# A change to a kernel

A Trainium2 kernel in raw Bass for eight cores. Each change is traced through the code before it is run; then its result is given, and at the end why.

## The inputs

The reference program's inputs, by name, type and shape, before any split over the cores:

~~~text
x: float32 [32, 512, 512]
cond_1024: float32 [32, 512]
mask_BxS_bk0: bool [32, 512]
L0_cond_ada_w: float32 [512, 1536]
L0_cond_ada_b: float32 [1536]
L0_cond_ssm_w1: float32 [512, 512]
L0_cond_ssm_b1: float32 [512]
L0_cond_ssm_w2: float32 [512, 512]
L0_cond_ssm_b2: float32 [512]
L0_cond_bwd_w1: float32 [512, 512]
L0_cond_bwd_b1: float32 [512]
L0_cond_bwd_w2: float32 [512, 512]
L0_cond_bwd_b2: float32 [512]
L0_cond_ffada_w: float32 [512, 1536]
L0_cond_ffada_b: float32 [1536]
L0_cond_ff_w1: float32 [512, 1024]
L0_cond_ff_b1: float32 [1024]
L0_cond_ff_w2: float32 [1024, 512]
L0_cond_ff_b2: float32 [512]
~~~

## The kernel

This version passes the check below. Parts that the changes do not touch are left out, as marked.

~~~python
from contextlib import ExitStack
import concourse.bass as bass
from concourse import mybir
F32 = mybir.dt.float32
BF16 = mybir.dt.bfloat16
F32R = mybir.dt.float32r
U32 = mybir.dt.uint32
I32 = mybir.dt.int32
ALU = mybir.AluOpType
ACT = mybir.ActivationFunctionType
AX = mybir.AxisListType
CORES = 8
P = 128
EPS = 1e-6
# ... lines 15 to 21 stand in the diff
    K = D // P
    J = 4
    W = J * P
    N = C // J
    LAST = N - 1
    PER = P // B
    HID = ff_w1.shape[1]
    M = HID // P
    HALF = M // 2
    G = 3
    SLOTS = G * P
    GROUP = [min(P, CAP - P * g) for g in range(G)]
    RING = 3
    NOT_MASKED = float(4 * T)
    TURN_AFTER = [2, 3, 4, 5]
    LATE_TURN_AFTER = [3, 4, 5, 6]
# ... lines 38 to 40 left out
    with ctx:
        def sb(name, shape, dt=F32):
            return ctx.enter_context(nc.sbuf_tensor(name, shape, dt))
        def sem(name):
            return ctx.enter_context(nc.semaphore(name))
# ... lines 46 to 50 left out
        y_hi, y_lo = sb("y_hi", [P, K, W], F32R), sb("y_lo", [P, K, W], F32R)
        whole = sb("whole", [P, 2, W])
        xhat = sb("xhat", [P, J, D])
# ... lines 54 to 56 left out
        scale_a, shift_a, gate_a, b2_a = [table_a[:, i, :] for i in range(4)]
        gate_b, gate_b2 = [table_b[:, i, :] for i in range(2)]
        scaleT, shiftT = sb("scaleT", [P, K, B]), sb("shiftT", [P, K, B])
# ... lines 60 to 71 left out
        upto, before, ones = halves[:, 0:P], halves[:, P:2 * P], halves[:, 2 * P:3 * P]
# ... lines 73 to 75 left out
        stat_all = sb("stat_all", [P, P, 2, J])
# ... lines 77 to 80 left out
        mask_u8 = sb("mask_u8", [P, C], mask.dtype)
# ... lines 82 to 92 left out
        stats, mean_var = sb("stats", [P, J, 6]), sb("mean_var", [P, J, 2])
        var_eps, minus_half = sb("var_eps", [P, J]), sb("minus_half", [P, J])
        stat = sb("stat", [P, 2, J])
        rstd = stat[:, 1, :]
        ps_o = [ctx.enter_context(nc.psum_tensor(f"ps_o{j}", [P, 512], F32)) for j in range(J)]
        ps_h = [ctx.enter_context(nc.psum_tensor(f"ps_h{i}", [P, 512], F32)) for i in range(2)]
        ps_x = [ctx.enter_context(nc.psum_tensor(f"ps_x{i}", [P, 512], F32)) for i in range(2)]
# ... lines 100 to 102 left out
        stat_d = nc.dram_tensor("stat_rows", [P, 2 * J], F32).ap()
# ... lines 104 to 106 left out
        mask_in, cond_in, rows_in, columns_in, b2_in, ff_b2_in = (
            sem("mask_in"), sem("cond_in"), sem("rows_in"), sem("columns_in"), sem("b2_in"), sem("ff_b2_in"))
# ... lines 109 to 114 left out
        xa_in, norm_stored = sem("xa_in"), sem("norm_stored")
# ... lines 116 to 122 left out
        first_done, kept, mods_done, tables_ready, gate_b2_ready, b2_summed = (
            sem("first_done"), sem("kept"), sem("mods_done"), sem("tables_ready"), sem("gate_b2_ready"),
# ... lines 125 to 127 left out
        ring_hi_ready, ring_lo_ready, ring_used = sem("ring_hi_ready"), sem("ring_lo_ready"), sem("ring_used")
        dve_step, waited = sem("dve_step"), sem("waited")
        mask_ready, totals_ps, totals_ready, ranks_ps, col_hot_ready, found_ps, tok_ready = (
            sem("mask_ready"), sem("totals_ps"), sem("totals_ready"), sem("ranks_ps"), sem("col_hot_ready"),
            sem("found_ps"), sem("tok_ready"))
        counts_ready, over_ready, over_zeroed, over_gated = (
            sem("counts_ready"), sem("over_ready"), sem("over_zeroed"), sem("over_gated"))
        again, again_raw, again_hi, again_lo, again_in, again_stored = (
# ... lines 136 to 143 stand in the diff
        class Pipe:
            def __init__(self, tag):
                self.stats_done = sem(f"{tag}_stats_done")
                self.mean_done = sem(f"{tag}_mean_done")
                self.var_ready = sem(f"{tag}_var_ready")
                self.rstd_ready = sem(f"{tag}_rstd_ready")
                self.scaled = sem(f"{tag}_scaled")
                self.xhat_ready = sem(f"{tag}_xhat_ready")
                self.x_turned = sem(f"{tag}_x_turned")
                self.shifted = sem(f"{tag}_shifted")
                self.y_hi_ready = sem(f"{tag}_y_hi_ready")
                self.y_lo_ready = sem(f"{tag}_y_lo_ready")
# ... lines 156 to 168 left out
        def x_tile(t):
            return x_sb[:, J * (t % 2):J * (t % 2) + J, :]
# ... lines 171 to 173 left out
        def to_all(vec):
            return vec.rearrange("(o d) -> o d", o=1).to_broadcast([P, vec.shape[0]])
        def to_rows(vec):
            return vec.rearrange("(o d) -> o d", o=1).to_broadcast([B, vec.shape[0]])
# ... lines 178 to 192 left out
        xa, xc, over, ssm_rows = raw[:, 2, :, :], raw[:, 2, 0:G, :], raw[:, 3, :, :], raw[:, 0, 0:G, :]
        thirds = [x_tile(1), xhat[:, :, :], raw[:, 0, :, :], raw[:, 1, :, :]]
        tables = [gate_b, scale_a, shift_a, gate_a]
        third_banks = [ps_o[0], ps_o[1], ps_x[0], ps_x[1]]
        @block.sync
        def _(sp):
            sp.dma_start(mask_u8[:, :], mask.rearrange("b s -> (b s)").rearrange("(p c) -> p c", c=C)
# ... lines 200 to 202 left out
            for i in range(4):
                c, k = (1, 0)[i // 2], K // 2 * (i % 2)
                sp.dma_start(early[:, i // 2, k:k + K // 2, :], third(ffada_w, c)[:, k:k + K // 2, :]
                             ).then_inc(early_in[i], DMA)
            def w1_columns(w):
                return w.rearrange("(k p) n -> p k n", p=P)
            def w2_rows(w):
                return w.rearrange("(m p) n -> p m n", p=P)
            for i in range(2):
                sp.dma_start(raw[:, 0, :, 2 * P * i:2 * P * i + 2 * P],
                             w1_columns(ff_w1[:, 2 * P * i:2 * P * i + 2 * P])).then_inc(w1_in[i], DMA)
            sp.dma_start(raw[:, 1, :, :], w1_columns(ff_w1[:, D:HID])).then_inc(w1_in[2], DMA)
            sp.dma_start(raw[:, 2, :, :], w2_rows(ff_w2[0:D, :])).then_inc(w2_in[0], DMA)
# ... lines 216 to 221 stand in the diff
                sp.dma_start(to[0:B, :], to_rows(vec)).then_inc(rows_in, DMA)
            def load_third(i, w, c):
                sp.dma_start(thirds[i], third(w, c)).then_inc(third_in[i], DMA)
            load_third(0, ffada_w, 2)
            sp.wait_ge(b.x_turned, K)
            load_third(1, ada_w, 1)
            sp.wait_ge(w1_lo_ready, HALF)
            load_third(2, ada_w, 0)
            sp.wait_ge(w1_lo_ready, M)
            load_third(3, ada_w, 2)
            sp.dma_start(b2_a, to_all(ssm_b2)).then_inc(b2_in, DMA)
            sp.dma_start(gate_b2, to_all(bwd_b2)).then_inc(b2_in, DMA)
# ... lines 234 to 239 stand in the diff
            sp.wait_ge(b2_summed, 1)
            sp.dma_start(gate_b2, to_all(ff_b2)).then_inc(ff_b2_in, DMA)
            sp.wait_ge(parts_done, 5)
# ... lines 243 to 267 stand in the diff
            sp.wait_ge(out_stored[1], DMA)
            load_x(3)
            for g in range(G):
                sp.wait_ge(a.out_ready, g + 1)
                sp.dma_start(ssm_d[P * g:P * g + GROUP[g], :], ssm_rows[0:GROUP[g], g, :]).then_inc(rows_stored, DMA)
            masked = outside(sp)
            store_out(2)
            for j in range(J - 1):
                sp.wait_ge(b.out_ready, J * LAST + j + 1)
                sp.dma_start(out_cols[:, J * LAST + j, :], x_tile(LAST)[:, j, :]).then_inc(out_stored[LAST], DMA)
            for i, (_, part) in enumerate(last_halves):
                sp.wait_ge(b.out_ready, C + i)
                sp.dma_start(out_cols[:, C - 1, part], x_tile(LAST)[:, J - 1, part]).then_inc(out_stored[LAST], DMA)
# ... lines 281 to 283 left out
            with sp.If(masked > CAP):
                all_stored()
                sp.sem_inc(again, 1)
                for r, (first, second) in enumerate((((ssm_w1, bwd_w1), (ssm_w2, bwd_w2)),
                                                     ((ff_w1[:, 0:D], ff_w1[:, D:HID]),
                                                      (ff_w2[0:D, :], ff_w2[D:HID, :])))):
# ... lines 290 to 295 left out
                    for t in range(N):
# ... lines 297 to 300 left out
                        sp.dma_start(x_tile(0), of[:, J * t:J * t + J, :]).then_inc(again_in, DMA)
                        sp.wait_ge(g_.out_ready, J * s + J)
                        to = out_cols if r else mid_cols
                        sp.dma_start(to[:, J * t:J * t + J, :], x_tile(0)).then_inc(again_stored, DMA)
# ... lines 305 to 307 left out
        def _(pool):
# ... lines 309 to 322 left out
            def power(pipe, t):
                for i, (first, end) in enumerate(((0, J - 1), (J - 1, J))):
                    pool.wait_ge(pipe.var_ready, 2 * t + i + 1)
                    nc.gpsimd.tensor_tensor(out=rstd[:, first:end], in0=var_eps[:, first:end],
                                            in1=minus_half[:, first:end], op=ALU.pow).then_inc(pipe.rstd_ready, 1)
            power(b, 0)
            for m in range(M):
                pool.wait_ge(w1_hi_ready, m + 1)
                nc.gpsimd.tensor_tensor(w1_cut(w1_lo, m), raw_w1(m), w1_cut(w1_hi, m).bitcast(F32), ALU.subtract
                                        ).then_inc(w1_lo_ready, 1)
            for m in range(M):
                pool.wait_ge(w2_hi_ready, m + 1)
                nc.gpsimd.tensor_tensor(w2_lo[:, m, :], raw_w2(m), w2_hi[:, m, :].bitcast(F32), ALU.subtract
                                        ).then_inc(w2_lo_ready, 1)
            pool.wait_ge(b2_in, 2 * DMA)
# ... lines 338 to 343 stand in the diff
            for g in range(G):
                nc.gpsimd.indirect_dma_start(
                    out=xc[0:GROUP[g], g, :], out_offset=None, in_=norm_d,
                    in_offset=bass.IndirectOffsetOnAxis(ap=tok_no[0:GROUP[g], g:g + 1], axis=0)
                ).then_inc(xc_in[g], DMA)
            power(b, 2)
            for i in range(2 * M):
                pool.wait_ge(ring_hi_ready, i + 1)
                if i < M:
                    to, cut = ring_w1(ring_lo, i), ring_w1(ring_hi, i)
                else:
                    to, cut = ring_lo[:, i % RING, :], ring_hi[:, i % RING, :]
                nc.gpsimd.tensor_tensor(to, ring_raw(i), cut.bitcast(F32), ALU.subtract).then_inc(ring_lo_ready, 1)
# ... lines 357 to 371 left out
        def _(act):
# ... lines 373 to 376 left out
            with nc.allow_non_contiguous_dma(reason="rows of 512 bytes"):
                for vec in (ff_b1, ssm_b1, bwd_b1, ffada_b[D:2 * D], ffada_b[0:D]):
# ... lines 379 to 384 left out
            def cut(to, of):
                return nc.scalar.activation(to, of, ACT.Copy)
            def cut_w1(m):
                cut(w1_cut(w1_hi, m), raw_w1(m)).then_inc(w1_hi_ready, 1)
            def cut_w2(m):
                act.wait_ge(w2_in[m // HALF], DMA)
                cut(w2_hi[:, m, :], raw_w2(m)).then_inc(w2_hi_ready, 1)
            def cut_input(pipe, ready, t, banks=(0, 1, 0, 1), of=ps_x, width=W, chunks=range(K)):
                for k in chunks:
                    act.wait_ge(ready, K * t + k + 1)
                    cut(y_hi[:, k, 0:width], of[banks[k]][:, 0:width]).then_inc(pipe.y_hi_ready, 1)
# ... lines 396 to 406 left out
            for i in range(2):
                act.wait_ge(parts_done, i + 1)
                for part in (slice(0, D // 2), slice(D // 2, D)):
                    cut(whole[:, i, part], ps_x[i][:, part]).then_inc(parts_ready, 1)
            act.wait_ge(w1_in[0], DMA)
            cut_w1(0)
            cut_input(b, b.shifted, 0, range(K), ps_o, W, (0,))
            cut_w1(1)
            cut_input(b, b.shifted, 0, range(K), ps_o, W, range(1, K))
# ... lines 416 to 423 left out
                        cut_w1(HALF + i)
                    elif i < HALF + M:
                        cut_w2(i - HALF)
            cut_hidden(b, 0, b1_b, ACT.Gelu_apprx_tanh, W, cut_weights)
            for i in range(4):
                act.wait_ge(mods_done, i + 1)
                if tables[i] is scale_a:
                    last = nc.scalar.activation(tables[i], third_banks[i][:, :], ACT.Identity, bias=one[:, 0:1])
# ... lines 432 to 438 stand in the diff
                act.wait_ge(ssm_in[i // HALF], DMA)
                if i < RING:
                    act.wait_ge(tok_ready, 1)
                elif i - RING < M:
                    act.wait_ge(a.h_summed, i - RING + 1)
                else:
                    act.wait_ge(ring_used, i - RING - M + 1)
                to = ring_w1(ring_hi, i) if i < M else ring_hi[:, i % RING, :]
                cut(to, ring_raw(i)).then_inc(ring_hi_ready, 1)
            for i in range(RING):
                cut_ring(i)
            cut_input(a, a.x_turned, 0, (0, 1, 0, 1), ps_x, CAP)
# ... lines 451 to 455 left out
            for k in range(K):
                act.wait_ge(b.shifted, K * 2 + k + 1)
                cut(y_hi[:, k, :], xhat[:, k, :]).then_inc(b.y_hi_ready, 1)
# ... lines 459 to 461 left out
            act.wait_ge(b.y_lo_ready, 3 * K)
            for f in range(K // 2):
                cut(xhat[:, f, 0:CAP], ps_o[f][:, 0:CAP]).then_inc(so_copied, 1)
            for t in (2, 3):
                cut_hidden(b, t, b1_b, ACT.Gelu_apprx_tanh)
                if t < LAST:
                    cut_input(b, b.shifted, t + 1)
            masked = outside(act)
            with act.If(masked > CAP):
                act.wait_ge(again, 1)
                for r in range(2):
# ... lines 473 to 475 left out
                    for m in range(M):
                        cut(w1_cut(w1_hi, m), raw_w1(m)).then_inc(again_hi, 1)
                    for m in range(M):
                        cut(w2_hi[:, m, :], raw_w2(m)).then_inc(again_hi, 1)
                    for t in range(N):
                        if r:
                            cut_input(g_, g_.shifted, t)
                        else:
                            cut_input(g_, g_.x_turned, t)
# ... lines 485 to 487 left out
        def _(dve):
# ... lines 489 to 495 left out
            def measure(pipe, t, tokens, arrived=None):
                def variance(first, end):
                    dve.wait_ge(pipe.mean_done, J * t + end)
                    nc.vector.tensor_scalar(var_eps[:, first:end], mean_var[:, first:end, 1], EPS, None, ALU.add
                                            ).then_inc(pipe.var_ready, 1)
                for j in range(J + 1):
                    if j < J:
                        if arrived:
                            dve.wait_ge(arrived[j], DMA)
                        nc.vector.bn_stats(stats[:, j, :], tokens[:, j, :]).then_inc(pipe.stats_done, 1)
                    if j:
                        dve.wait_ge(pipe.stats_done, J * t + j)
                        nc.vector.bn_aggr(mean_var[:, j - 1, :], stats[:, j - 1, :]).then_inc(pipe.mean_done, 1)
                    if j == J - 1:
                        variance(0, j)
                    if j == J:
                        variance(j - 1, j)
            def scale(pipe, t, tokens, to, by, columns=range(J)):
                dve.wait_ge(pipe.mean_done, J * t + J)
                for j in columns:
                    nc.vector.scalar_tensor_tensor(out=to[:, j, :], in0=tokens[:, j, :], scalar=mean_var[:, j, 0:1],
                                                   in1=by, op0=ALU.subtract, op1=ALU.mult).then_inc(pipe.scaled, 1)
            def normal(pipe, t, to, plus):
                for j in range(J):
                    dve.wait_ge(pipe.rstd_ready, 2 * t + 1 + (j == J - 1))
                    dve.wait_ge(pipe.scaled, J * t + j + 1)
                    nc.vector.scalar_tensor_tensor(out=to[:, j, :], in0=to[:, j, :], scalar=rstd[:, j:j + 1],
                                                   in1=plus, op0=ALU.mult, op1=ALU.add).then_inc(pipe.xhat_ready, 1)
            def centre(pipe, t, tokens):
                dve.wait_ge(pipe.mean_done, J * t + J)
                for j in range(J):
                    dve.wait_ge(pipe.rstd_ready, 2 * t + 1 + (j == J - 1))
                    nc.vector.tensor_scalar(xhat[:, j, :], tokens[:, j, :], mean_var[:, j, 0:1], rstd[:, j:j + 1],
                                            ALU.subtract, ALU.mult).then_inc(pipe.xhat_ready, 1)
            def with_stat(i, op):
                whole_tile = xhat[:, :, :].rearrange("n k (j p) -> n k j p", j=J)
                by = stat_all[:, :, i:i + 1, :].rearrange("n p o j -> n o j p").to_broadcast([P, K, J, P])
                return nc.vector.tensor_tensor(whole_tile, whole_tile, by, op)
            def by_token(bank):
                return bank[:, :].rearrange("p (j b q) -> p j b q", j=J, b=B)
            def to_tokens(table):
                return table.rearrange("p (o b u) -> p o b u", o=1, u=1).to_broadcast([P, J, B, PER])
            def modulate(pipe, t, k, bank, by, turned):
                dve.wait_ge(pipe.x_turned, K * turned + k + 1)
                nc.vector.tensor_tensor(by_token(bank), by_token(bank), to_tokens(by), ALU.mult).then_inc(pipe.scaled, 1)
            def add_shift(pipe, t, k, bank, plus):
                dve.wait_ge(pipe.scaled, K * t + k + 1)
                nc.vector.tensor_tensor(by_token(bank), by_token(bank), to_tokens(plus), ALU.add).then_inc(pipe.shifted, 1)
            def chunk_input(pipe, t, k, turned):
                modulate(pipe, t, k, ps_x[k % 2], scaleT[:, k, :], turned)
                add_shift(pipe, t, k, ps_x[k % 2], shiftT[:, k, :])
            def low_input(pipe, t, banks=(0, 1, 0, 1), of=ps_x, width=W, chunks=range(K)):
                for k in chunks:
                    dve.wait_ge(pipe.y_hi_ready, K * t + k + 1)
# ... lines 550 to 555 stand in the diff
                    nc.vector.tensor_tensor(h_lo[:, m, 0:width], whole[:, m % 2, 0:width],
                                            h_hi[:, m, 0:width].bitcast(F32), ALU.subtract
                                            ).then_inc(pipe.h_lo_ready, 1)
                    between(m)
            def find_1():
                dve.wait_ge(mask_in, DMA)
                dve.wait_ge(consts_set, 5)
                nc.vector.tensor_copy(mask_bf[:, :], mask_u8[:, :]).then_inc(mask_ready, 1)
                link(nc.vector.tensor_copy(mask_f[:, :], mask_u8[:, :]))
                nc.vector.tensor_scalar(unmasked[:, :], mask_f[:, C - J:C], -NOT_MASKED, NOT_MASKED, ALU.mult, ALU.add)
# ... lines 566 to 570 left out
            def find_2():
# ... lines 572 to 576 left out
                nc.vector.scalar_tensor_tensor(out=counts[0:1, 0:1], in0=other_count[:, :], scalar=float(T),
                                               in1=last_count[:, :], op0=ALU.mult, op1=ALU.add
                                               ).then_inc(counts_ready, 1)
            def find_3():
# ... lines 581 to 584 left out
                nc.vector.tensor_tensor(edges[:, 0:1], edges[:, 1:2], col_total[:, :], ALU.subtract)
                link(nc.vector.tensor_scalar(in_col, slot_no, edges[:, 1:2], None, ALU.is_lt))
                nc.vector.scalar_tensor_tensor(out=col_hot, in0=slot_no, scalar=edges[:, 0:1], in1=in_col,
                                               op0=ALU.is_ge, op1=ALU.mult).then_inc(col_hot_ready, 1)
                nc.vector.tensor_tensor(over_no[:, :], ps_h[1][:, 3 * P:3 * P + J], unmasked[:, :], ALU.add
                                        ).then_inc(over_ready, 1)
            def find_4():
# ... lines 592 to 594 left out
                link(nc.vector.tensor_tensor(upto_slot, found[:, :, 0:P - 1], slots.to_broadcast([P, G, P - 1]),
                                             ALU.is_le))
                link(nc.vector.tensor_reduce(place[:, :], upto_slot, AX.X, ALU.add))
                nc.vector.scalar_tensor_tensor(out=tok_no[:, :], in0=place[:, :], scalar=float(J),
                                               in1=found[:, :, P - 1], op0=ALU.mult, op1=ALU.add
# ... lines 600 to 608 left out
            measure(b, 0, x_tile(0), [x0_in[j // 2] for j in range(J)])
            centre(b, 0, x_tile(0))
# ... lines 611 to 615 left out
            def keep(i, table, bank, bias, plus, first, end):
                dve.wait_ge(first_done, i + 1)
                bias = bias[:, first:end].rearrange("p (k o) -> p k o", o=1).to_broadcast([P, end - first, B])
# ... lines 619 to 623 left out
            keep(0, scaleT, ps_o[K - 1], scale_col, 1.0, 0, K)
            for k in range(K - 1):
                modulate(b, 0, k, ps_o[k], scaleT[:, k, :], 0)
            keep(1, shiftT, ps_h[1], shift_col, 0.0, 0, 1)
            add_shift(b, 0, 0, ps_o[0], shiftT[:, 0, :])
            keep(2, shiftT, ps_x[1], shift_col, 0.0, 1, K)
            add_shift(b, 0, 1, ps_o[1], shiftT[:, 1, :])
            modulate(b, 0, K - 1, ps_o[K - 1], scaleT[:, K - 1, :], 0)
            for k in range(2, K):
                add_shift(b, 0, k, ps_o[k], shiftT[:, k, :])
            low_input(b, 0, range(K), ps_o)
            def between_0(m):
                if m == 1:
                    find_4()
                if m == 2:
                    dve.wait_ge(pick_ready, 1)
                    nc.vector.tensor_copy(spread[:, :].rearrange("p (b q) -> p b q", q=PER),
                                          pick[:, :].rearrange("p (b o) -> p b o", o=1).to_broadcast([P, B, PER])
                                          ).then_inc(spread_ready, 1)
            def based(t):
                nc.vector.tensor_tensor(x_tile(t), x_tile(t), table_b[:, 1:2, :].to_broadcast([P, J, D]), ALU.add
                                        ).then_inc(b.biased, 1)
            def gate_sub(t, j, summed, part=slice(0, D)):
                nc.vector.tensor_tensor(summed, summed, gate_b[:, part], ALU.mult).then_inc(b.gated, 1)
            def add_sub(t, j, summed, part=slice(0, D), more=0):
                dve.wait_ge(b.gated, J * t + j + 1 + more)
                to = x_tile(t)[:, j, part]
# ... lines 651 to 657 left out
                    add_sub(t, j, ps_o[j][:, :])
            low_hidden(b, 0, between_0)
            dve.wait_ge(rows_in, 4 * DMA)
            dve.wait_ge(b.h_lo_ready, M)
            for i in range(4):
                dve.wait_ge(parts_done, 3 + i)
                if i >= 2:
                    dve.wait_ge(mods_done, i - 1)
# ... lines 666 to 689 stand in the diff
            def between_1(m):
                if m == 0:
                    gate_sub(0, 0, ps_o[0][:, :])
                    gate_sub(0, 1, ps_o[1][:, :])
                    add_sub(0, 0, ps_o[0][:, :])
                if m == 1:
                    add_sub(0, 1, ps_o[1][:, :])
                    gate_sub(0, 2, ps_o[2][:, :])
                    gate_sub(0, 3, ps_o[3][:, :])
                if m == 2:
                    add_sub(0, 2, ps_o[2][:, :])
                    add_sub(0, 3, ps_o[3][:, :])
            low_hidden(b, 1, between_1)
# ... lines 703 to 722 stand in the diff
                if m in GATE_AFTER:
                    gate_sub(1, GATE_AFTER.index(m), ps_o[GATE_AFTER.index(m)][:, :])
# ... lines 725 to 733 stand in the diff
                nc.vector.tensor_copy(xhat[:, f, 0:CAP], ps_o[f][:, 0:CAP]).then_inc(so_copied, 1)
            def ssm_row(g):
                n = GROUP[g]
                dve.wait_ge(so_turned, g + 1)
                nc.vector.tensor_tensor(ssm_rows[0:n, g, :], ps_o[g][0:n, :], b2_a[0:n, :], ALU.add
                                        ).then_inc(a.out_ready, 1)
            def gate_over(j):
                dve.wait_ge(over_in[j], DMA)
                nc.vector.tensor_tensor(over[:, j, :], over[:, j, :], gate_a, ALU.mult).then_inc(over_gated, 1)
            def add_over(j):
                dve.wait_ge(over_gated, j + 1)
                to = x_tile(3)[:, j, :]
                nc.vector.tensor_tensor(to, to, over[:, j, :], ALU.add).then_inc(x3_fixed, 1)
            def between_2(m):
# ... lines 748 to 759 left out
                if m == 6:
                    gate_over(3)
                    add_over(2)
                    add_over(3)
                if m == 7:
                    dve.wait_ge(x3_fixed, J)
                    measure(b, 3, x_tile(3))
            low_hidden(b, 2, between_2)
# ... lines 768 to 774 stand in the diff
            based(3)
            dve.wait_ge(b.biased, N)
            for j in range(J - 1):
                dve.wait_ge(b.o_summed, N + j)
                gate_sub(LAST, j, ps_o[j][:, :])
                add_sub(LAST, j, ps_o[j][:, :])
            for i, (bank, part) in enumerate(last_halves):
                dve.wait_ge(b.o_summed, N + J - 1 + i)
# ... lines 783 to 785 left out
            with dve.If(masked > CAP):
                dve.wait_ge(again, 1)
                for r in range(2):
                    for m in range(M):
                        dve.wait_ge(again_hi, 2 * M * r + m + 1)
                        nc.vector.tensor_tensor(w1_cut(w1_lo, m), raw_w1(m), w1_cut(w1_hi, m).bitcast(F32),
                                                ALU.subtract).then_inc(again_lo, 1)
                    for m in range(M):
                        dve.wait_ge(again_hi, 2 * M * r + M + m + 1)
                        nc.vector.tensor_tensor(w2_lo[:, m, :], raw_w2(m), w2_hi[:, m, :].bitcast(F32),
                                                ALU.subtract).then_inc(again_lo, 1)
                    for t in range(N):
                        s = N * r + t
                        tokens = x_tile(0)
                        dve.wait_ge(again_in, DMA * (s + 1))
                        measure(g_, s, tokens)
                        if r:
                            centre(g_, s, tokens)
                        else:
                            scale(g_, s, tokens, xhat, scale_a)
                            normal(g_, s, xhat, shift_a)
                        for k in range(K):
                            if r:
                                chunk_input(g_, s, k, s)
                            low_input(g_, s, chunks=(k,))
                        low_hidden(g_, s)
                        if r:
                            nc.vector.tensor_tensor(tokens, tokens, table_b[:, 1:2, :].to_broadcast([P, J, D]), ALU.add
# ... lines 814 to 816 left out
                        for j in range(J):
                            if r:
                                nc.vector.tensor_tensor(ps_o[j][:, :], ps_o[j][:, :], gate_b, ALU.mult
                                                        ).then_inc(g_.gated, 1)
                                dve.wait_ge(g_.gated, J * s + j + 1)
                                nc.vector.tensor_tensor(tokens[:, j, :], ps_o[j][:, :], tokens[:, j, :], ALU.add
                                                        ).then_inc(g_.out_ready, 1)
                            else:
# ... lines 825 to 827 left out
                                nc.vector.tensor_tensor(ps_o[j][:, :], ps_o[j][:, :], gate_a, ALU.mult
                                                        ).then_inc(g_.gated, 1)
                                dve.wait_ge(g_.gated, J * s + j + 1)
                                nc.vector.scalar_tensor_tensor(
                                    out=tokens[:, j, :], in0=ps_o[j][:, :], scalar=mask_f[:, J * t + j:J * t + j + 1],
                                    in1=tokens[:, j, :], op0=ALU.mult, op1=ALU.add).then_inc(g_.out_ready, 1)
                dve.wait_ge(again_in, DMA)
        @block.tensor
        def _(pe):
# ... lines 837 to 857 left out
            def strips(to, of, arrived, meanwhile=0):
# ... lines 859 to 865 left out
                last.then_inc(parts_done, 1)
# ... lines 867 to 871 left out
            def turn_first(k):
                for j in range(J):
                    last = nc.tensor.transpose(ps_o[k][:, P * j:P * j + P], xhat[:, j, P * k:P * k + P], ident)
                last.then_inc(b.x_turned, 1)
# ... lines 876 to 900 left out
            def turn_chunk(pipe, t, k, turned):
                if k == 0:
                    pe.wait_ge(pipe.xhat_ready, J * turned + J)
                if k >= 2:
                    pe.wait_ge(pipe.y_lo_ready, K * t + k - 1)
                for j in range(J):
                    last = nc.tensor.transpose(ps_x[k % 2][:, P * j:P * j + P], xhat[:, j, P * k:P * k + P], ident)
                last.then_inc(pipe.x_turned, 1)
            def turn_slots(k):
                if k >= 2:
                    pe.wait_ge(a.y_lo_ready, k - 1)
# ... lines 912 to 917 left out
                last.then_inc(a.x_turned, 1)
            def first_steps():
                def product(m, k, w, y, **ends):
                    return nc.tensor.matmul(ps_h[m][:, :], w[:, k, P * m:P * m + P], y[:, k, :], **ends)
                for k in range(K):
                    pe.wait_ge(b.y_hi_ready, k + 1)
                    if k == 0:
                        pe.wait_ge(w1_hi_ready, 1)
                    product(0, k, w1_hi, y_hi, start=(k == 0), stop=False)
                    if k == 0:
                        pe.wait_ge(w1_lo_ready, 1)
                    product(0, k, w1_lo, y_hi, start=False, stop=False)
# ... lines 930 to 932 left out
                    product(1, k, w1_hi, y_hi, start=(k == 0), stop=False)
                pe.wait_ge(w1_lo_ready, 2)
                for k in range(K):
                    product(1, k, w1_lo, y_hi, start=False, stop=False)
                for m in range(2):
                    for k in range(K):
                        pe.wait_ge(b.y_lo_ready, k + 1)
# ... lines 940 to 942 left out
            def layer1(pipe, s, between=lambda m: None, steps=range(M)):
                for m in steps:
# ... lines 945 to 949 left out
                    for k in range(K):
                        if m == 0:
                            pe.wait_ge(pipe.y_hi_ready, K * s + k + 1)
                        nc.tensor.matmul(to, w1_hi[:, k, part], y_hi[:, k, :], start=(k == 0), stop=False)
                        nc.tensor.matmul(to, w1_lo[:, k, part], y_hi[:, k, :], start=False, stop=False)
                    for k in range(K):
                        if m == 0:
                            pe.wait_ge(pipe.y_lo_ready, K * s + k + 1)
# ... lines 958 to 965 left out
            def layer2(pipe, s, turn, turn_after=TURN_AFTER):
                for m in range(M):
                    if pipe is b and s == 0:
                        pe.wait_ge(w2_lo_ready, m + 1)
                    pe.wait_ge(pipe.h_lo_ready, M * s + m + 1)
                    for j in range(J):
                        last = add_products(j, m, ps_o[j][:, :])
                    if m == M - 1:
                        last.then_inc(pipe.o_summed, 1)
                    if m in turn_after:
                        turn(turn_after.index(m))
# ... lines 977 to 991 left out
                spread_parts(i, third_banks[i][:, :]).then_inc(mods_done, 1)
            later_strips(0)
            later_strips(1)
            pe.wait_ge(tok_ready, 1)
            later_strips(2)
            later_table(0)
            later_strips(3)
            later_table(1)
# ... lines 1000 to 1011 stand in the diff
                if m >= 2:
                    pe.wait_ge(a.h_hi_ready, m - 1)
                pe.wait_ge(ring_lo_ready, m + 1)
                cut_hi, cut_lo = ring_w1(ring_hi, m), ring_w1(ring_lo, m)
                for k in range(K):
                    if m == 0:
                        pe.wait_ge(a.y_lo_ready, k + 1)
                    to, hi, lo = ps_h[m % 2][:, 0:CAP], y_hi[:, k, 0:CAP], y_lo[:, k, 0:CAP]
# ... lines 1020 to 1036 left out
                last.then_inc(a.o_summed if m == M - 1 else ring_used, 1)
            def turn_ssm(m):
                if m == 0:
                    pe.wait_ge(so_copied, K)
                    for g in range(G):
                        n = GROUP[g]
                        for f in range(K):
                            last = nc.tensor.transpose(ps_o[g][0:n, P * f:P * f + P], xhat[:, f, P * g:P * g + n],
                                                       ident)
# ... lines 1046 to 1052 stand in the diff
                for m in range(M):
                    if j == 0:
                        pe.wait_ge(b.h_lo_ready, M * LAST + m + 1)
                    last = add_products(j, m, ps_o[j][:, :])
                last.then_inc(b.o_summed, 1)
            for bank, part in last_halves:
                for m in range(M):
                    last = add_products(J - 1, m, bank, part)
                last.then_inc(b.o_summed, 1)
            masked = outside(pe)
            with pe.If(masked > CAP):
                pe.wait_ge(again, 1)
                for s in range(2 * N):
                    for k in range(K):
                        turn_chunk(g_, s, k, s)
# ... lines 1068 to 1071 left out
                    layer2(g_, s, lambda k: None)
                pe.wait_ge(again_lo, 2 * M)
WEIGHTS = ['L0_cond_ada_w', 'L0_cond_ada_b', 'L0_cond_ssm_w1', 'L0_cond_ssm_b1', 'L0_cond_ssm_w2', 'L0_cond_ssm_b2',
           'L0_cond_bwd_w1', 'L0_cond_bwd_b1', 'L0_cond_bwd_w2', 'L0_cond_bwd_b2', 'L0_cond_ffada_w',
           'L0_cond_ffada_b', 'L0_cond_ff_w1', 'L0_cond_ff_b1', 'L0_cond_ff_w2', 'L0_cond_ff_b2']
def kernel(**inputs):
    import numpy as np
    import concourse.bacc as bacc
    from concourse.bass_utils import run_bass_kernel_spmd
    x, mask = np.asarray(inputs['x']), np.asarray(inputs['mask_BxS_bk0'])
    rows, length, features = x.shape
    own = length // CORES
    per = P // rows
# ... lines 1085 to 1100 stand in the diff
    done = run_bass_kernel_spmd(nc, maps, core_ids=list(range(CORES)))
    out = np.empty((rows, length, features), dtype=np.float32)
    for core in range(CORES):
        for b in range(rows):
            out[b, (core + b) % CORES + CORES * order] = done.results[core]["out_0"][b]
    return out
~~~

## The check

Each version is built for the chip and then run in the instruction-level simulator with its race detector on. The run must end, and the outputs must be finite and agree with the reference within bounds. A version can fail by a data race, a semaphore race, a deadlock, NaN or inf, wrong values, a read of memory that it has not written, or a refusal by the build. The simulator fills memory that was never written with NaN and refuses most reads of bytes that still belong to an earlier tile. The race detector takes semaphore waits and drains, with what follows from them, as order. Queue order serves between TensorE's matmuls and transposes, except in the row-tile case below; on another engine it does not order a compute instruction's write after an earlier compute instruction's read, whatever the distance. It also counts as data races, when nothing orders them, two engines on one PSUM bank and 32-partition quadrant, reads included; two matmuls from different row tiles of one tiling mode into one bank and quadrant; and two Pool instructions in which different Q7 cores both read or both write the same 16 partitions, the cores being counted from each operand's start partition. A wait on an engine's compute instruction covers its earlier compute instructions. Most reads of SBUF or PSUM bytes last written under another tensor's name are refused, padding included.

## Change 1, to the kernel above

~~~diff
--- before.py
+++ after.py
@@ -15,7 +15,7 @@
 DMA = 16
 CAP = 288
 def build(nc, x, cond, mask, ada_w, ada_b, ssm_w1, ssm_b1, ssm_w2, ssm_b2, bwd_w1, bwd_b1, bwd_w2, bwd_b2,
-          ffada_w, ffada_b, ff_w1, ff_b1, ff_w2, ff_b2, x2_by_feature, out):
+          ffada_w, ffada_b, ff_w1, ff_b1, ff_w2, ff_b2, x_by_feature, out):
     B, S, D = x.shape
     T = B * S
     C = T // P
@@ -136,8 +136,8 @@
             sem("again"), sem("again_raw"), sem("again_hi"), sem("again_lo"), sem("again_in"), sem("again_stored"))
         x3_fixed = sem("x3_fixed")
         so_copied, so_turned = sem("so_copied"), sem("so_turned")
-        x2_turned_in, stat_stored, stat_in = sem("x2_turned_in"), sem("stat_stored"), sem("stat_in")
-        x2_centred, x2_normal = sem("x2_centred"), sem("x2_normal")
+        turned_in, stat_stored, stat_in = sem("turned_in"), sem("stat_stored"), sem("stat_in")
+        centred, normalised = sem("centred"), sem("normalised")
         mean_copied = sem("mean_copied")
         pick_ready, spread_ready, parts_done, parts_ready = (
             sem("pick_ready"), sem("spread_ready"), sem("parts_done"), sem("parts_ready"))
@@ -216,6 +216,14 @@
             sp.dma_start(raw[:, 3, :, :], w2_rows(ff_w2[D:HID, :])).then_inc(w2_in[1], DMA)
             def load_x(t):
                 sp.dma_start(x_tile(t), x_cols[:, J * t:J * t + J, :]).then_inc(x_in[t - 1], DMA)
+            def stats_to_all(turn, n):
+                sp.wait_ge(mean_copied, n)
+                sp.wait_ge(b.rstd_ready, 2 * turn)
+                sp.dma_start(stat_d, stat[:, :, :].rearrange("p i j -> p (i j)")).then_inc(stat_stored, DMA)
+                sp.wait_ge(stat_stored, n * DMA)
+                sp.dma_start(stat_all[:, :, :, :].rearrange("n p i j -> n (p i j)"),
+                             stat_d.rearrange("(o p) q -> o (p q)", o=1).to_broadcast([P, P * 2 * J])
+                             ).then_inc(stat_in, DMA)
             sp.wait_ge(zeroed, 2)
             for to, vec in ((gate_b, ffada_b[2 * D:3 * D]), (scale_a, ada_b[D:2 * D]), (shift_a, ada_b[0:D]),
                             (gate_a, ada_b[2 * D:3 * D])):
@@ -234,6 +242,8 @@
             sp.wait_ge(w2_lo_ready, HALF)
             sp.wait_ge(parts_done, 3)
             load_x(1)
+            sp.wait_ge(parts_done, 4)
+            sp.dma_start(xhat[:, :, :], x_by_feature[0]).then_inc(turned_in, DMA)
             sp.dma_start(xa, x_cols[:, J * LAST:J * LAST + J, :]).then_inc(xa_in, DMA)
             sp.wait_ge(w2_lo_ready, M)
             sp.dma_start(raw[:, 3, :, :], w1_columns(ssm_w1)).then_inc(ssm_in[0], DMA)
@@ -243,25 +253,19 @@
             sp.dma_start(raw[:, 0, :, :], w1_columns(bwd_w1)).then_inc(ssm_in[1], DMA)
             sp.wait_ge(parts_done, 6)
             sp.dma_start(raw[:, 1, :, :], w2_rows(ssm_w2)).then_inc(ssm_in[2], DMA)
+            stats_to_all(1, 1)
             sp.wait_ge(a.xhat_ready, J)
             sp.dma_start(norm_d.rearrange("(p j) d -> p j d", j=J), xa).then_inc(norm_stored, DMA)
             def store_out(t):
                 sp.wait_ge(b.out_ready, J * t + J)
                 sp.dma_start(out_cols[:, J * t:J * t + J, :], x_tile(t)).then_inc(out_stored[t], DMA)
-            def stats_to_all(t, n):
-                sp.wait_ge(mean_copied, n)
-                sp.wait_ge(b.rstd_ready, 2 * t)
-                sp.dma_start(stat_d, stat[:, :, :].rearrange("p i j -> p (i j)")).then_inc(stat_stored, DMA)
-                sp.wait_ge(stat_stored, n * DMA)
-                sp.dma_start(stat_all[:, :, :, :].rearrange("n p i j -> n (p i j)"),
-                             stat_d.rearrange("(o p) q -> o (p q)", o=1).to_broadcast([P, P * 2 * J])
-                             ).then_inc(stat_in, DMA)
-            sp.wait_ge(b.x_turned, 2 * K)
-            sp.dma_start(xhat[:, :, :], x2_by_feature).then_inc(x2_turned_in, DMA)
+            sp.wait_ge(b.y_lo_ready, 2 * K)
+            sp.dma_start(xhat[:, :, :], x_by_feature[1]).then_inc(turned_in, DMA)
             store_out(0)
             sp.wait_ge(out_stored[0], DMA)
             load_x(2)
-            stats_to_all(3, 1)
+            sp.wait_ge(stat_in, DMA)
+            stats_to_all(3, 2)
             sp.wait_ge(a.x_turned, K)
             sp.dma_start(raw[:, 2, :, :], w2_rows(bwd_w2)).then_inc(ssm_in[3], DMA)
             store_out(1)
@@ -338,6 +342,7 @@
             pool.wait_ge(mods_done, 1)
             nc.gpsimd.tensor_tensor(b2_a, b2_a, gate_b2, ALU.add).then_inc(b2_summed, 1)
             power(b, 1)
+            pool.wait_ge(stat_stored, DMA)
             power(a, 0)
             wait_alone(pool, tok_ready, 1)
             wait_alone(pool, norm_stored, DMA)
@@ -432,7 +437,9 @@
                 else:
                     last = cut(tables[i], third_banks[i][:, :])
                 last.then_inc(tables_ready, 1)
-            cut_input(b, b.shifted, 1)
+            for k in range(K):
+                act.wait_ge(b.shifted, K + k + 1)
+                cut(y_hi[:, k, :], xhat[:, k, :]).then_inc(b.y_hi_ready, 1)
             cut_hidden(b, 1, b1_b, ACT.Gelu_apprx_tanh)
             load_table(ACT.Gelu)
             def cut_ring(i):
@@ -550,6 +557,17 @@
                     nc.vector.tensor_tensor(y_lo[:, k, 0:width], of[banks[k]][:, 0:width],
                                             y_hi[:, k, 0:width].bitcast(F32), ALU.subtract
                                             ).then_inc(pipe.y_lo_ready, 1)
+            def mean_aside(n):
+                dve.wait_ge(b.mean_done, n * J)
+                nc.vector.tensor_copy(stat[:, 0, :], mean_var[:, :, 0]).then_inc(mean_copied, 1)
+            def scale_chunks(t):
+                for k in range(K):
+                    chunk = by_token(xhat[:, k, :])
+                    nc.vector.tensor_tensor(chunk, chunk, to_tokens(scaleT[:, k, :]), ALU.mult).then_inc(b.scaled, 1)
+            def shift_chunks(t):
+                for k in range(K):
+                    add_shift(b, t, k, xhat[:, k, :], shiftT[:, k, :])
+                low_input(b, t, range(K), [xhat[:, k, :] for k in range(K)])
             def low_hidden(pipe, s, between=lambda m: None, width=W):
                 for m in range(M):
                     dve.wait_ge(pipe.h_hi_ready, M * s + m + 1)
@@ -666,24 +684,25 @@
                 add_parts(i, third_banks[i], tables[i])
             dve.wait_ge(x_in[0], DMA)
             measure(b, 1, x_tile(1))
-            centre(b, 1, x_tile(1))
-            dve.wait_ge(xa_in, DMA)
-            measure(a, 0, xa)
+            mean_aside(2)
+            dve.wait_ge(ff_b2_in, DMA)
             dve.wait_ge(tables_ready, 4)
-            chunk_input(b, 1, 0, 1)
-            scale(a, 0, xa, xa, scale_a, (0, 1))
-            low_input(b, 1, chunks=(0,))
-            chunk_input(b, 1, 1, 1)
-            scale(a, 0, xa, xa, scale_a, (2, 3))
-            low_input(b, 1, chunks=(1,))
-            dve.wait_ge(ff_b2_in, DMA)
             nc.vector.tensor_tensor(gate_b2, gate_b2, gate_b, ALU.mult).then_inc(gate_b2_ready, 1)
-            chunk_input(b, 1, 2, 1)
             dve.wait_ge(gate_b2_ready, 1)
             based(0)
-            low_input(b, 1, chunks=(2,))
-            chunk_input(b, 1, 3, 1)
-            low_input(b, 1, chunks=(3,))
+            dve.wait_ge(xa_in, DMA)
+            dve.wait_ge(b.rstd_ready, 4)
+            measure(a, 0, xa)
+            dve.wait_ge(turned_in, DMA)
+            dve.wait_ge(stat_in, DMA)
+            with_stat(0, ALU.subtract).then_inc(centred, 1)
+            scale(a, 0, xa, xa, scale_a, (0, 1))
+            dve.wait_ge(centred, 1)
+            with_stat(1, ALU.mult).then_inc(normalised, 1)
+            scale(a, 0, xa, xa, scale_a, (2, 3))
+            dve.wait_ge(normalised, 1)
+            scale_chunks(1)
+            shift_chunks(1)
             normal(a, 0, xa, shift_a)
             dve.wait_ge(b.biased, 1)
             dve.wait_ge(b.o_summed, 1)
@@ -703,20 +722,17 @@
             based(1)
             dve.wait_ge(x_in[1], DMA)
             measure(b, 2, x_tile(2))
-            dve.wait_ge(b.mean_done, 3 * J)
-            nc.vector.tensor_copy(stat[:, 0, :], mean_var[:, :, 0]).then_inc(mean_copied, 1)
+            mean_aside(3)
             low_input(a, 0, (0, 1, 0, 1), ps_x, CAP, (0, 1))
-            dve.wait_ge(x2_turned_in, DMA)
-            dve.wait_ge(stat_in, DMA)
-            with_stat(0, ALU.subtract).then_inc(x2_centred, 1)
+            dve.wait_ge(turned_in, 2 * DMA)
+            dve.wait_ge(stat_in, 2 * DMA)
+            with_stat(0, ALU.subtract).then_inc(centred, 1)
             low_input(a, 0, (0, 1, 0, 1), ps_x, CAP, (2,))
-            dve.wait_ge(x2_centred, 1)
-            with_stat(1, ALU.mult).then_inc(x2_normal, 1)
+            dve.wait_ge(centred, 2)
+            with_stat(1, ALU.mult).then_inc(normalised, 1)
             low_input(a, 0, (0, 1, 0, 1), ps_x, CAP, (3,))
-            dve.wait_ge(x2_normal, 1)
-            for k in range(K):
-                nc.vector.tensor_tensor(by_token(xhat[:, k, :]), by_token(xhat[:, k, :]), to_tokens(scaleT[:, k, :]),
-                                        ALU.mult).then_inc(b.scaled, 1)
+            dve.wait_ge(normalised, 2)
+            scale_chunks(2)
             dve.wait_ge(b.biased, 2)
             dve.wait_ge(b.o_summed, 2)
             def between_a(m):
@@ -725,9 +741,7 @@
                 if m in ADD_AFTER:
                     add_sub(1, ADD_AFTER.index(m), ps_o[ADD_AFTER.index(m)][:, :])
             low_hidden(a, 0, between_a, CAP)
-            for k in range(K):
-                add_shift(b, 2, k, xhat[:, k, :], shiftT[:, k, :])
-            low_input(b, 2, range(K), [xhat[:, k, :] for k in range(K)])
+            shift_chunks(2)
             dve.wait_ge(a.o_summed, 1)
             dve.wait_ge(b.y_lo_ready, 3 * K)
             for f in range(K // 2, K):
@@ -768,7 +782,7 @@
             centre(b, 3, x_tile(3))
             based(2)
             for k in range(K):
-                chunk_input(b, 3, k, 2)
+                chunk_input(b, 3, k, 1)
                 low_input(b, 3, chunks=(k,))
             gate_tile(2)
             low_hidden(b, 3)
@@ -1000,12 +1014,9 @@
             later_table(2)
             later_table(3)
             pe.wait_ge(tables_ready, 2)
-            def turn_after_tables(k):
-                if k == 0:
-                    pe.wait_ge(tables_ready, 4)
-                turn_chunk(b, 1, k, 1)
-            layer2(b, 0, turn_after_tables, LATE_TURN_AFTER)
+            layer2(b, 0, None, ())
             layer1(b, 1)
+            pe.wait_ge(tables_ready, 4)
             pe.wait_ge(b.out_ready, J)
             layer2(b, 1, turn_slots)
             for m in range(M):
@@ -1046,7 +1057,7 @@
                         last.then_inc(so_turned, 1)
             layer1(b, 2, turn_ssm)
             pe.wait_ge(a.out_ready, G)
-            layer2(b, 2, lambda k: turn_chunk(b, 3, k, 2), LATE_TURN_AFTER)
+            layer2(b, 2, lambda k: turn_chunk(b, 3, k, 1), LATE_TURN_AFTER)
             layer1(b, 3)
             pe.wait_ge(b.out_ready, J * LAST)
             for j in range(J - 1):
@@ -1085,16 +1096,16 @@
     order = np.arange(own).reshape(own // per, per).T.reshape(-1)
     def share(array, core):
         return np.ascontiguousarray(np.stack([array[b, (core + b) % CORES::CORES][order] for b in range(rows)]))
-    def third_by_feature(tokens):
-        tile = tokens.reshape(P, -1, features)[:, 8:12, :]
-        return np.ascontiguousarray(tile.transpose(2, 1, 0).reshape(features // P, P, -1).transpose(1, 0, 2))
+    def by_feature(tokens):
+        tiles = [tokens.reshape(P, -1, features)[:, 4 * t:4 * t + 4, :].transpose(2, 1, 0) for t in (1, 2)]
+        return np.ascontiguousarray(np.stack([tile.reshape(features // P, P, -1).transpose(1, 0, 2) for tile in tiles]))
     same = {name: np.ascontiguousarray(np.asarray(inputs[name])) for name in ['cond_1024'] + WEIGHTS}
     maps = [dict(same, x=share(x, core), mask=share(mask, core)) for core in range(CORES)]
     for m in maps:
-        m['x2_by_feature'] = third_by_feature(m['x'])
+        m['x_by_feature'] = by_feature(m['x'])
     nc = bacc.Bacc("TRN2", target_bir_lowering=False, num_devices=CORES)
     args = [nc.dram_tensor(f"in_{name}", maps[0][name].shape, mybir.dt.from_np(maps[0][name].dtype),
-                           kind="ExternalInput").ap() for name in ['x', 'cond_1024', 'mask'] + WEIGHTS + ['x2_by_feature']]
+                           kind="ExternalInput").ap() for name in ['x', 'cond_1024', 'mask'] + WEIGHTS + ['x_by_feature']]
     args.append(nc.dram_tensor("out_0", (rows, length // CORES, features), F32, kind="ExternalOutput").ap())
     build(nc, *args)
     maps = [{f"in_{name}": array for name, array in m.items()} for m in maps]
~~~

### Trace

1. Hunks in order.
- The input is renamed `x_by_feature` and now holds two tiles. Semaphores become `turned_in`, `centred`, `normalised`.
- SP: `stats_to_all(turn, n)` moves up. It touches `stat`, `stat_d`, `stat_all`, `stat_stored`, `stat_in`.
- SP: after `parts_done` 4, `xhat` is loaded from `x_by_feature[0]`.
- SP: `stats_to_all(1, 1)` follows the `ssm_w2` load. The second `xhat` load waits `b.y_lo_ready` 2*K. `stats_to_all(3, 2)` follows a wait on `stat_in`.
- Pool: `stat_stored` is waited for between `power(b, 1)` and `power(a, 0)`.
- ACT: tile 1 cuts `y_hi` from `xhat`, not from `ps_x`.
- DVE: helpers `mean_aside`, `scale_chunks`, `shift_chunks`. Tile 1 no longer uses `centre` or `chunk_input`. Tiles 2 and 3 get new counts.
- PE: the turns for tile 1 go, `tables_ready` 4 moves, and tile 3 turns with `turned` 1.
- Host: `by_feature` stacks tiles 1 and 2.

2. Host layout. `tiles` takes token columns 4t..4t+3, transposes to [D, 4, P], then reshapes to [K, P, 512] and [P, K, 512]. For t=2 this is columns 8:12, as in the removed function. Index 0 is tile 1 and index 1 is tile 2, matching the two loads. Closed.

3. Who still uses `xhat` when tile 1 arrives? `thirds[1]` is `xhat[:, :, :]`, loaded after `b.x_turned` K, so tile 0's transposes are done. Parts 1 and 2 are the early ones and DVE waits `parts_done` 3+i for third i, so third 1's products end at 4. The load waits exactly 4. The later tile-2 load waits `b.y_lo_ready` 2*K = 8. The last `low_input` read is then done, and the ACT cuts precede it through `y_hi_ready`. Closed.

4. Counts for tile 3. `centre` now runs for tiles 0 and 3 only, so `b.xhat_ready` reaches 8. PE waits J*1+J = 8. `b.x_turned` reaches K from tile 0, and tile 3's chunk k brings K+k+1, which `modulate` awaits with `turned` 1. `b.scaled` gains K per tile: tile 1 gives 5..8, tile 2 9..12, tile 3 13..16, and `add_shift` waits K*t+k+1. Closed.

5. Can ACT overwrite `y_hi` for tile 1 while PE reads tile 0's? The cut comes after `cut_hidden(b, 0, ...)` for all M steps in ACT's program. The body of `cut_hidden` is left out. DVE's `low_hidden(b, 0, between_0)` waits `h_hi_ready` for all m, which can only be formed from layer 1's sums, and the shift follows that. No fault is found in the printed lines.

6. Banks. `layer2(b, 0, None, ())` never calls `turn`, since `m in ()` is false. `ps_x` holds tables 2 and 3 until `tables_ready` 4, and PE waits for 4 before `layer2(b, 1, turn_slots)`, whose turns are the next printed use of `ps_x`. Closed.

7. Does the new DVE order reuse `mean_var` too early? `mean_aside(2)` waits `b.mean_done` 8 and reads `mean_var`. `measure(a, 0, xa)` rewrites it. Between them stands `dve.wait_ge(gate_b2_ready, 1)`, on a later DVE instruction than the copy, which covers it. `var_eps` is read by Pool's `power(b, 1)`, and DVE waits `b.rstd_ready` 4 before `measure(a, ...)`. Closed.

8. Is `stat` complete when SP reads it for tile 1? The count of `b.rstd_ready` follows from `power`: two increments per call. `power(b, 0)` brings it to 2, `power(b, 1)` to 4, `power(b, 2)` to 6. The two calls are:
`sp.wait_ge(b.rstd_ready, 2 * turn)` with turn=1 waits 2.
With turn=3 it waits 6.
The second call, for tile 2, therefore waits for `power(b, 2)`. The first call, for tile 1, waits only for `power(b, 0)`; tile 1's rstd exists at 4. The DMA `sp.dma_start(stat_d, stat[:, :, :]...)` reads `stat[:, 1, :]`, which is `rstd`, the bytes that `power(b, 1)` writes.

9. Could another wait order `power(b, 1)` before that DMA?
- `mean_copied` 1 comes from DVE's copy after the measurement. `var_ready` 3 and 4 precede it, but those are Pool's permission to start and say nothing of its end. DVE's own wait on `b.rstd_ready` 4 stands later, after `based(0)`.
- `b2_summed` 1 is incremented by the Pool instruction in front of `power(b, 1)`.
- `parts_done` 6 comes from PE's strips for third 3. Their data is loaded after `w1_lo_ready` M, an early Pool event. DVE passes `parts_done` 6 before it measures tile 1, so those strips do not depend on tile 1's power.
- `w2_lo_ready` M also precedes `power(b, 1)` on Pool.
- SP's wait `a.xhat_ready` J stands after the call.
None covers it.

10. Does the opposite order exist, the DMA before Pool's write? `pool.wait_ge(stat_stored, DMA)` stands after `power(b, 1)`, so it protects against `power(a, 0)` and Pool's later writes only. The read and the writes of `rstd` are unordered. The bytes were written by `power(b, 0)`, so an early read gives tile 0's rstd, finite, not NaN.

11. Remaining semaphores. `turned_in` reaches 32 only after `b.y_lo_ready` 8, which follows DVE's wait for 16. The second `stat_stored` increment needs `mean_copied` 2, after DVE has passed `normal(a, ...)`, hence after Pool's wait for 16. `stat_in` is waited at 16 by SP before the second broadcast. For progress, SP's first `stats_to_all` needs `mean_copied` 1, and DVE needs only `x_in[0]` and earlier events for that. `ff_b2_in` is issued before it. No cycle appears.

12. Ranking. The one fault found is step 8's wait value: 2 instead of 4. On every schedule the detector sees the DMA's read of `stat[:, 1, :]` and Pool's `power(b, 1)` writes with nothing between them. Wrong values for tile 1 would follow only if the read lands first. The forecast is a data race on `stat`, between the SP-issued store to `stat_d` and Pool's pow.

Verdict before the run: it fails with a data race (chance of passing: 4 in 100).

### Result

The version failed with a data race.

~~~text
RaceCondition: Single-core race (core 0)
READ(stat) without proper synchronization with prior op WRITE(stat) which is Pool instruction #34, but this READ is only synchronized with Pool instructions through #33. The current op is SDMA packets on HWDGE queue of SP (qSPDynamicHW) engines 0,1,2,3,4,5,6,7,8,9,10,11,12,13,14,15 (#29 on engine 0).
Prior Instruction I-253 :  PL TensorTensor wait:S[b_var_ready]>=3 out=[dt.float32@stat_set+4:[[8, 128], [1, 3]]] in=[dt.float32@var_eps_set:[[4, 128], [1, 3]], dt.float32@minus_half_set:[[4, 128], [1, 3]]] op=AluOpType.pow  update:S[b_rstd_ready]++1
Current Instruction I-94 :  SP DMACopy wait:S[b_rstd_ready]>=2 out=[dt.float32@stat_rows_set:[[8, 128], [1, 8]]] in=[dt.float32@stat_set:[[8, 128], [1, 8]]] queue=qSPDynamicHW mode=Copy oob_is_err=True cce_op=AluOpType.bypass single_packet=False ant_dge_precooked=True  update:S[stat_stored]+=16
~~~

## Trying a fix

Steps 8 and 9 already found this fault. The message's DMACopy into `stat_rows` waits `b_rstd_ready` >= 2 from `stats_to_all(1, 1)`, while Pool #34 is the first pow of `power(b, 1)`, which waits `b_var_ready` >= 3. The call must pass turn 2, giving 4; `stats_to_all(3, 2)` already waits 6.

~~~diff
--- before.py
+++ after.py
@@ -254,5 +254,5 @@
             sp.wait_ge(parts_done, 6)
             sp.dma_start(raw[:, 1, :, :], w2_rows(ssm_w2)).then_inc(ssm_in[2], DMA)
-            stats_to_all(1, 1)
+            stats_to_all(2, 1)
             sp.wait_ge(a.xhat_ready, J)
             sp.dma_start(norm_d.rearrange("(p j) d -> p j d", j=J), xa).then_inc(norm_stored, DMA)
~~~

A wait for 4 covers both pows of `power(b, 1)`, so the store reads the finished rstd of tile 1. `power(b, 1)` needs only `mean_done` work of tile 1 and `b2_summed`, and Pool waits for `stat_stored` after it, so no cycle forms. The second call keeps its 6. A fault hidden behind this race, perhaps in the left-out lines around `y_hi` or `xhat`, is the remaining risk, and it looks small. Chance of passing: 93 in 100.

The patched version passed the check.

The patched version passed, so the call with turn 2 cures the race; it was not run on a chip. The wait for 4 adds no order beyond what the store needs and gives up no part of the change. The forecast says "`power(b, 1)` needs only" tile 1's `mean_done` work "and `b2_summed`": Pool itself increments `b2_summed`; what it waits for there is `b2_in`, `mods_done` 1 and `b.var_ready` 3 and 4.

## Why change 1 failed

By itself, a wait on a cumulative semaphore orders a read after the writes whose increments its count includes, and, where these are compute instructions, after the earlier compute instructions on their engine, but not after later writes. The rule comes from the code's counts and the message. Before the change the one call, `stats_to_all(3, 1)`, waited for 6 and so covered tile 2. A chip would be at risk too (not run): the Trainium skill's overview says that engines synchronize only through semaphores, and an early read would send tile 0's rstd for some or all columns.

The trace in hindsight. The forecast was right, and by the real cause. Step 8 decided it, and steps 9 and 10 completed it by ruling out the other waits as cover.

Step 5 rested partly on the omitted body of `cut_hidden`. The patched version, which differs only in the call's first argument, passes with the layout, `xhat`, bank, count and progress arrangements of steps 2 to 7 and 11 in place, in the simulator; no run tested any of them alone. The reading in step 10, that an early read gives finite tile 0 values, was not observed, since the failing run stopped at the race.

To carry over. When a helper that waits on a cumulative semaphore gains a second call for another tile, list what each producer call brings the count to, and check that the argument gives at least the count after that tile's own write, not the one before, unless another wait already orders the read after that write.
